# A change to a kernel

A Trainium2 kernel in Tile. Each change is traced through the code before it is run; then its result is given, and at the end why.

## The inputs

The reference program's inputs, by name, type and shape:

~~~text
x: float32 [8, 112, 512]
ctx_2048: float32 [8, 375, 512]
L0_attn_W_K: float32 [16, 128, 512]
L0_attn_W_Q: float32 [16, 128, 512]
L0_attn_W_V: float32 [16, 128, 512]
L0_attn_W_O: float32 [512, 2048]
L0_xattn_Wq: float32 [512, 512]
L0_xattn_Wk: float32 [512, 512]
L0_xattn_Wv: float32 [512, 512]
L0_ffn_gate_w: float32 [8, 512]
L0_ffn_expert_gate: float32 [8, 352, 512]
L0_ffn_expert_up: float32 [8, 352, 512]
L0_ffn_expert_down: float32 [8, 512, 352]
L0_ffn_shared_gate: float32 [704, 512]
L0_ffn_shared_up: float32 [704, 512]
L0_ffn_shared_down: float32 [512, 704]
~~~

## The kernel

This version passes the check below.

~~~python
from contextlib import ExitStack
import concourse.bass as bass
import concourse.tile as tile
from concourse import mybir
from concourse._compat import with_exitstack
F32 = mybir.dt.float32
I32 = mybir.dt.int32
AF = mybir.ActivationFunctionType
ALU = mybir.AluOpType
AX = mybir.AxisListType
P = 128
B, S, D = 8, 112, 512
NT = B * S
TT = NT // P
SP = P - S
ND = D // P
HALF = NT // 2
H, DH = 16, 128
GH = 4
NG = H // GH
M, MC = 375, 125
NM = M // MC
XH, XD = 32, 16
GW = 32
VW = 32
E, TOPK, FF = 8, 2, 352
FCH = ((0, 128), (128, 128), (256, 96))
SH = 704
SL = 128
NS = (NT * TOPK - E) // SL + E
LN_EPS, RMS_EPS = 1e-5, 1e-6
C_ID = 0
C_MASK = C_ID + P
C_TRI = C_MASK + S
C_EO = C_TRI + E * E
C_UP = C_EO + 2
C_STEP = C_UP + P
C_INC = C_STEP + TT
C_TILE = C_INC + E * E
C_SUM = C_TILE + NS
C_END = C_SUM + E
def seq(ap, b):
    if b:
        return ap[..., (b - 1) * P : (b - 1) * P + S]
    axes = " ".join("abcd"[: len(ap.shape) - 1])
    return ap.rearrange(f"{axes} (t i) -> {axes} t i", t=TT)[..., S:]
def like_seq(ap, b):
    if b:
        return ap
    axes = " ".join("abcd"[: len(ap.shape) - 1])
    return ap.rearrange(f"{axes} (t i) -> {axes} t i", t=TT)
@with_exitstack
def decoder_layer(
    ctx: ExitStack, tc: tile.TileContext, x, ctxT, wqk, wv_all, wo, wx, wgate, wsgu, wsd, wegu, wed_a, wed_b, consts, out
):
    nc = tc.nc
    PSUM = bass.MemoryType.PSUM
    cpool = ctx.enter_context(tc.tile_pool(name="const", bufs=1))
    dpool = ctx.enter_context(tc.tile_pool(name="dram", bufs=1, space=bass.MemoryType.DRAM))
    xpool = ctx.enter_context(tc.tile_pool(name="resid", bufs=1))
    xn3pool = ctx.enter_context(tc.tile_pool(name="normed3", bufs=1))
    lnpool = ctx.enter_context(tc.tile_pool(name="ln", bufs=2))
    wpool = ctx.enter_context(tc.tile_pool(name="weights", bufs=3))
    mm = ctx.enter_context(tc.tile_pool(name="mm", bufs=4, space=PSUM))
    sc = ctx.enter_context(tc.tile_pool(name="sc", bufs=4, space=PSUM))
    attention = ctx.enter_context(ExitStack())
    xnpool = attention.enter_context(tc.tile_pool(name="normed", bufs=1))
    ctxpool = attention.enter_context(tc.tile_pool(name="ctx", bufs=2))
    cst = cpool.tile([P, C_END], F32, name="cst")
    ident = cst[:, C_ID : C_ID + P]
    mask = cst[:S, C_MASK : C_MASK + S]
    tri = cst[:, C_TRI : C_TRI + E * E]
    eps_ln = cpool.tile([P, 1], F32, name="eps_ln")
    nc.vector.memset(eps_ln, LN_EPS)
    eps_rms = cpool.tile([P, 1], F32, name="eps_rms")
    nc.vector.memset(eps_rms, RMS_EPS)
    xs = []
    for t in range(TT):
        r = xpool.tile([P, D], F32, name=f"x{t}")
        (nc.scalar if t % 2 else nc.sync).dma_start(out=r, in_=x[t * P : (t + 1) * P, :])
        xs.append(r)
    nc.gpsimd.dma_start(out=cst, in_=consts)
    gw = cpool.tile([P, ND, GW], F32, name="gw")
    ones = cpool.tile([P, P], F32, name="ones")
    nc.vector.memset(ones, 1.0)
    zeros = cpool.tile([P, D], F32, name="zeros")
    nc.gpsimd.memset(zeros, 0.0)
    slots = dpool.tile([NS * SL, D], F32, name="slots")
    routed = dpool.tile([NS * SL, D], F32, name="routed")
    def psum(pool, name):
        return pool.tile([P, 512], F32, tag=pool.name, name=name)
    def load_w(pool, src, name):
        t = pool.tile([P, 4, 512], F32, tag="w", name=name)
        nc.sync.dma_start(out=t, in_=src)
        return t
    def load_ctx(b):
        t = ctxpool.tile([P, ND, M], F32, name=f"ctx{b}", tag="ctx")
        with tc.issue_after(first_weights):
            nc.sync.dma_start(out=t, in_=ctxT[b])
        return t
    def ln_begin(name):
        return lnpool.tile([P, TT, 2], F32, tag="mv", name=f"mv_{name}")
    def ln_stats(mv, t):
        st = lnpool.tile([P, 6], F32, tag="st", name="st")
        nc.vector.bn_stats(st, xs[t])
        nc.vector.bn_aggr(mv[:, t, :], st)
    def ln_rstd(mv, lo, hi):
        rs = lnpool.tile([P, TT], F32, tag="rs", name="rs")
        nc.scalar.activation(rs[:, lo:hi], mv[:, lo:hi, 1], AF.Sqrt, bias=eps_ln)
        nc.vector.reciprocal(rs[:, lo:hi], rs[:, lo:hi])
        return rs
    def ln_normed(mv, rs, t):
        xn = lnpool.tile([P, D], F32, tag="xn", name="xn")
        nc.vector.tensor_scalar(xn, xs[t], mv[:, t, 0:1], rs[:, t : t + 1], ALU.subtract, ALU.mult)
        return xn
    def ln_apply(mv, rs, t, xnT):
        xn = ln_normed(mv, rs, t)
        pt = psum(mm, "ln_t")
        for c in range(ND):
            nc.tensor.transpose(pt[:, c * P : (c + 1) * P], xn[:, c * P : (c + 1) * P], ident)
        nc.scalar.copy(xnT[:, :, t * P : (t + 1) * P], pt.rearrange("p (c s) -> p c s", c=ND))
    xn1 = xnpool.tile([P, ND, NT], F32, tag="xnT", name="xn1")
    mv1 = ln_begin("1")
    def norm1(lo, hi):
        for t in range(lo, hi):
            ln_stats(mv1, t)
        return [ln_rstd(mv1, lo, hi)] * (hi - lo)
    rs1 = norm1(0, 2) + norm1(2, 4)
    for t in range(4):
        ln_apply(mv1, rs1[t], t, xn1)
    mv2 = ln_begin("2")
    with ExitStack() as sa:
        wvpool = sa.enter_context(tc.tile_pool(name="weights_vo", bufs=3))
        qkp = sa.enter_context(tc.tile_pool(name="qk", bufs=1))
        vp = sa.enter_context(tc.tile_pool(name="v", bufs=TT))
        v0p = sa.enter_context(tc.tile_pool(name="v0", bufs=2))
        sp = sa.enter_context(tc.tile_pool(name="soft", bufs=3))
        zp = sa.enter_context(tc.tile_pool(name="z", bufs=1))
        def softmax(b, qT, kT, q0):
            ps = psum(sc, "s")
            for h in range(GH):
                nc.tensor.matmul(
                    like_seq(ps[:S, h * S : (h + 1) * S], b),
                    qT[:, h, (b - 1) * P : (b - 1) * P + S] if b else q0[:, h, :],
                    seq(kT[:, h, :], b),
                    start=True,
                    stop=True,
                )
            s = sp.tile([S, GH, S], F32, tag="s", name="s", bufs=5)
            nc.vector.tensor_tensor(
                s,
                ps[:S, : GH * S].rearrange("q (h p) -> q h p", h=GH),
                mask[:, None, :].to_broadcast([S, GH, S]),
                ALU.add,
            )
            mx = sp.tile([S, GH], F32, tag="mx", name="mx")
            nc.vector.tensor_reduce(mx, s, AX.X, ALU.max)
            nc.vector.tensor_tensor(s, s, mx[:, :, None].to_broadcast([S, GH, S]), ALU.subtract)
            nc.scalar.activation(s, s, AF.Exp, scale=float(DH) ** -0.5)
            sm = sp.tile([S, GH], F32, tag="sm", name="sm")
            nc.vector.tensor_reduce(sm, s, AX.X, ALU.add)
            nc.vector.reciprocal(sm, sm)
            nc.gpsimd.tensor_tensor(s, s, sm[:, :, None].to_broadcast([S, GH, S]), ALU.mult)
            return s
        def turn(s):
            pt = psum(sc, "pT")
            for h in range(GH):
                nc.tensor.transpose(pt[:S, h * S : (h + 1) * S], s[:, h, :], ident[:S, :S])
            sT = sp.tile([S, GH, S], F32, tag="sT", name="sT")
            nc.scalar.copy(sT, pt[:S, : GH * S].rearrange("p (h q) -> p h q", h=GH))
            return sT
        def weighted(b, sT, v, zT):
            pz = psum(sc, "z")
            for h in range(GH):
                nc.tensor.matmul(
                    pz[:, h * S : (h + 1) * S],
                    v[:S, h * DH : (h + 1) * DH],
                    sT[:, h, :],
                    start=True,
                    stop=True,
                )
            nc.vector.tensor_copy(
                seq(zT, b), like_seq(pz[:, : GH * S].rearrange("p (h q) -> p h q", h=GH), b)
            )
        for g in range(NG):
            if g == 0:
                wq, wk = (wpool.tile([P, 4, 512], F32, tag="w", name=f"w{i}_0") for i in range(2))
                for h in range(GH):
                    for i, w in enumerate((wq, wk)):
                        nc.sync.dma_start(out=w[:, h, :], in_=wqk[i, g][:, h, :])
            else:
                wq, wk = (load_w(wpool, wqk[i, g], f"w{i}_{g}") for i in range(2))
            wv = load_w(wvpool, wv_all[g], f"w2_{g}")
            wog = wvpool.tile([P, 4, 512], F32, tag="w", name=f"wo_{g}")
            load = nc.sync.dma_start(out=wog, in_=wo[g])
            if g == 0:
                first_weights = load.ins
                with tc.issue_after(first_weights):
                    nc.sync.dma_start(out=gw, in_=wgate)
                    nc.sync.dma_start(
                        out=slots.rearrange("(j p) d -> p j d", p=P),
                        in_=zeros[:, None, :].to_broadcast([P, NS, D]),
                    )
            qT = qkp.tile([P, GH, NT], F32, tag="qT", name="qT")
            kT = qkp.tile([P, GH, NT], F32, tag="kT", name="kT")
            zT = zp.tile([P, GH, NT], F32, tag="zT", name="zT")
            for half in range(2):
                cols = bass.ds(half * HALF, HALF)
                for h in range(GH):
                    if g == 0 and half == 0 and h == 1:
                        rs1 = norm1(4, TT)
                        for t in range(4, TT):
                            ln_apply(mv1, rs1[t - 4], t, xn1)
                    for w, dst, copy in ((wq, qT, nc.scalar.copy), (wk, kT, nc.vector.tensor_copy)):
                        ps = psum(mm, "qk")
                        for c in range(ND):
                            nc.tensor.matmul(
                                ps[:, :HALF],
                                w[:, h, c * P : (c + 1) * P],
                                xn1[:, c, cols],
                                start=(c == 0),
                                stop=(c == ND - 1),
                            )
                        copy(dst[:, h, cols], ps[:, :HALF])
            soft, turned, vals = {}, {}, {}
            vals[0] = v0p.tile([S, GH * DH], F32, tag="v0", name="v0")
            def value(t):
                ps = psum(mm, "v")
                for c in range(ND):
                    nc.tensor.matmul(
                        ps, xn1[:, c, t * P : (t + 1) * P], wv[:, c, :], start=(c == 0), stop=(c == ND - 1)
                    )
                vals[t + 1] = vp.tile([P, GH * DH], F32, tag="v", name="v")
                nc.scalar.copy(vals[t + 1], ps)
                nc.sync.dma_start(out=vals[0][t * SP : (t + 1) * SP, :], in_=vals[t + 1][S:, :])
            def project_o(t):
                ps = psum(mm, "o")
                for h in range(GH):
                    nc.tensor.matmul(
                        ps,
                        zT[:, h, t * P : (t + 1) * P],
                        wog[:, h, :],
                        start=(h == 0),
                        stop=(h == GH - 1),
                    )
                nc.vector.tensor_tensor(xs[t], ps, xs[t], ALU.add)
                if g == NG - 1:
                    ln_stats(mv2, t)
            q0 = vp.tile([P, GH, S], F32, tag="q0", name="q0", bufs=1)
            nc.gpsimd.tensor_copy(like_seq(q0, 0), seq(qT, 0))
            for i, b in enumerate((1, 0, 2, 3, 4)):
                soft[b] = softmax(b, qT, kT, q0)
                value(i)
            for i in (5, 6):
                value(i)
            for b in (1, 0):
                turned[b] = turn(soft.pop(b))
            for b in range(1, B):
                if b + 4 < B:
                    soft[b + 4] = softmax(b + 4, qT, kT, q0)
                if b + 1 < B:
                    turned[b + 1] = turn(soft.pop(b + 1))
                weighted(b, turned.pop(b), vals.pop(b), zT)
                if b == 2:
                    weighted(0, turned.pop(0), vals.pop(0), zT)
                elif b > 2:
                    project_o(b - 3)
            project_o(TT - 2)
            project_o(TT - 1)
    mv3 = ln_begin("3")
    xn2 = xnpool.tile([P, ND, NT], F32, tag="xnT", name="xn2")
    xn3 = xn3pool.tile([P, ND, NT], F32, name="xn3")
    with ExitStack() as xa:
        kvp = xa.enter_context(tc.tile_pool(name="kv", bufs=2))
        v1p = xa.enter_context(tc.tile_pool(name="v1", bufs=1))
        krp = xa.enter_context(tc.tile_pool(name="kraw", bufs=1))
        qp = xa.enter_context(tc.tile_pool(name="xq", bufs=2))
        qtp = xa.enter_context(tc.tile_pool(name="xqT", bufs=2))
        ep = xa.enter_context(tc.tile_pool(name="exp", bufs=5))
        otp = xa.enter_context(tc.tile_pool(name="oT", bufs=2))
        o0p = xa.enter_context(tc.tile_pool(name="oT0", bufs=1))
        op = xa.enter_context(tc.tile_pool(name="xo", bufs=2))
        wxk, wxv, wxq = (load_w(wpool, wx[i], f"wx{i}") for i in range(3))
        ctxs = {0: load_ctx(0)}
        rawk, rawq, keys, queries, turned = {}, {}, {}, {}, {}
        values = [v1p.tile([MC, NM, XH, VW], F32, name=f"v1_{i}") for i in range(2)]
        for v in values:
            nc.gpsimd.memset(v[:, :, :, XD:], 0.0)
            nc.gpsimd.memset(v[:, :, :, XD : XD + 1], 1.0)
        def head_squares(ps, n, dst, sums):
            nc.scalar.copy(dst, ps[:n, :])
            sq = krp.tile([P, 512], F32, tag="sq", name="sq", bufs=2)
            nc.gpsimd.tensor_tensor(sq[:n], dst, dst, ALU.mult)
            nc.vector.tensor_reduce(sums, sq[:n].rearrange("p (h d) -> p h d", h=XH), AX.X, ALU.add)
        def rms_scale(t):
            nc.scalar.activation(t, t, AF.Sqrt, bias=eps_rms[: t.shape[0]], scale=1.0 / XD)
            nc.vector.reciprocal(t, t)
        def project_k(b, m):
            if m == 0:
                rawk[b] = (
                    krp.tile([MC, NM, 512], F32, tag="kraw", name="kraw"),
                    krp.tile([MC, NM, XH], F32, tag="kss", name="kss"),
                )
            k, ss = rawk[b]
            ps = psum(mm, "k")
            for c in range(ND):
                nc.tensor.matmul(
                    ps[:MC, :],
                    ctxs[b][:, c, m * MC : (m + 1) * MC],
                    wxk[:, c, :],
                    start=(c == 0),
                    stop=(c == ND - 1),
                )
            head_squares(ps, MC, k[:, m, :], ss[:, m, :])
        def project_v(b, m):
            ps = psum(mm, "xv")
            for c in range(ND):
                nc.tensor.matmul(
                    ps[:MC, :],
                    ctxs[b][:, c, m * MC : (m + 1) * MC],
                    wxv[:, c, :],
                    start=(c == 0),
                    stop=(c == ND - 1),
                )
            nc.vector.tensor_copy(
                values[b % 2][:, m, :, :XD], ps[:MC, :].rearrange("p (h d) -> p h d", h=XH)
            )
        def project_q(t):
            q = qp.tile([P, 512], F32, tag="q", name="q")
            ss = qp.tile([P, XH], F32, tag="qss", name="qss")
            ps = psum(mm, "q")
            for c in range(ND):
                nc.tensor.matmul(
                    ps,
                    xn2[:, c, t * P : (t + 1) * P],
                    wxq[:, c, :],
                    start=(c == 0),
                    stop=(c == ND - 1),
                )
            head_squares(ps, P, q, ss)
            rawq[t] = (q, ss)
        def normed_q(t):
            q, qss = rawq.pop(t)
            rms_scale(qss)
            q3 = q.rearrange("p (h d) -> p h d", h=XH)
            nc.vector.tensor_tensor(q3, q3, qss[:, :, None].to_broadcast([P, XH, XD]), ALU.mult)
            pt = psum(mm, "qT")
            for c in range(ND):
                nc.tensor.transpose(pt[:, c * P : (c + 1) * P], q[:, c * P : (c + 1) * P], ident)
            nc.scalar.copy(xn2[:, :, t * P : (t + 1) * P], pt.rearrange("p (c s) -> p c s", c=ND))
        def spread_q(b):
            queries[b] = qtp.tile([P, ND, 2, S], F32, tag="qT2", name="qT2")
            for e in range(2):
                nc.vector.tensor_scalar(
                    like_seq(queries[b][:, :, e, :], b),
                    seq(xn2, b),
                    cst[:, C_EO + e : C_EO + e + 1],
                    None,
                    ALU.mult,
                )
        def normed_k(b):
            k, kss = rawk.pop(b)
            rms_scale(kss.rearrange("p m h -> p (m h)"))
            keys[b] = kvp.tile([P, ND, M], F32, tag="kT2", name="kT2")
            for m in range(NM):
                k3 = k[:, m, :].rearrange("p (h d) -> p h d", h=XH)
                nc.vector.tensor_tensor(
                    k3, k3, kss[:, m, :, None].to_broadcast([MC, XH, XD]), ALU.mult
                )
                pt = psum(mm, "kT")
                for c in range(ND):
                    nc.tensor.transpose(
                        pt[:, c * MC : (c + 1) * MC], k[:, m, c * P : (c + 1) * P], ident[:MC, :MC]
                    )
                nc.scalar.copy(
                    keys[b][:, :, m * MC : (m + 1) * MC],
                    pt[:, : ND * MC].rearrange("p (c s) -> p c s", c=ND),
                )
        def exp_scores(b, cp, m):
            e = ep.tile([MC, 2, 4, 2, S], F32, tag="e", name="e")
            strips = [psum(sc, f"xs{j}") for j in range(4)]
            for ci in range(2):
                for j in range(4):
                    rows = slice(32 * j, 32 * j + 32)
                    nc.tensor.matmul(
                        strips[j][:MC, ci * 2 * S : (ci + 1) * 2 * S],
                        keys[b][rows, 2 * cp + ci, m * MC : (m + 1) * MC],
                        queries[b][rows, 2 * cp + ci, :, :],
                        start=True,
                        stop=True,
                    )
            for j in range(4):
                nc.scalar.activation(
                    e[:, :, j, :, :].rearrange("p c e s -> p c (e s)"),
                    strips[j][:MC, : 4 * S].rearrange("p (c f) -> p c f", c=2),
                    AF.Exp,
                    scale=float(XD) ** -0.5,
                )
            return e
        def weigh(b, cp, es):
            ps = psum(mm, "pv")
            v = values[b % 2]
            for g in range(4):
                for m in range(NM):
                    for j in range(4):
                        h = 4 * g + j
                        nc.tensor.matmul(
                            ps[VW * j : VW * (j + 1), g * S : (g + 1) * S],
                            v[:, m, 16 * cp + h, :],
                            es[m][:, h // 8, (h % 8) // 2, h % 2, :],
                            start=(m == 0),
                            stop=(m == NM - 1),
                        )
            if cp == 0:
                if b == 0:
                    turned[0] = o0p.tile([P, 2, 4, S], F32, name="oT0")
                else:
                    turned[b] = otp.tile([P, 2, 4, P], F32, tag="oT", name="oT")
                    nc.gpsimd.tensor_copy(
                        turned[b][:, :, :, S:], turned[0][:, :, :, (b - 1) * SP : b * SP]
                    )
            nc.vector.tensor_copy(
                turned[b][:, cp, :, :S], ps[:, : 4 * S].rearrange("p (g s) -> p g s", g=4)
            )
        def attend(t):
            oT = turned.pop(t + 1)
            for cp in range(2):
                ps = psum(mm, "o_t")
                for g in range(4):
                    nc.tensor.transpose(ps[:, g * P : (g + 1) * P], oT[:, cp, g, :], ident)
                o = ps.rearrange("p (h d) -> p h d", h=16)
                r = op.tile([P, 16, 1], F32, tag="r", name="r")
                nc.vector.reciprocal(r, o[:, :, XD : XD + 1])
                w = op.tile([P, 16, XD], F32, tag="t", name="t")
                nc.vector.tensor_tensor(w, o[:, :, :XD], r.to_broadcast([P, 16, XD]), ALU.mult)
                half = xs[t][:, cp * 256 : (cp + 1) * 256]
                nc.gpsimd.tensor_tensor(half, half, w.rearrange("p h d -> p (h d)"), ALU.add)
            ln_stats(mv3, t)
        for m in range(NM):
            project_k(0, m)
        for lo, hi in ((0, 4), (4, TT)):
            rs2 = ln_rstd(mv2, lo, hi)
            for t in range(lo, hi):
                ln_apply(mv2, rs2, t, xn2)
                if t >= 1:
                    project_q(t - 1)
                if t >= 2:
                    normed_q(t - 2)
        project_q(TT - 1)
        normed_q(TT - 2)
        project_v(0, 0)
        normed_k(0)
        project_v(0, 1)
        normed_q(TT - 1)
        spread_q(0)
        project_v(0, 2)
        pending = None
        for b in range(B):
            for cp in range(2):
                es = []
                for m in range(NM):
                    es.append(exp_scores(b, cp, m))
                    if m == 0 and pending is not None:
                        weigh(*pending)
                    if m == 1 and cp == 0 and b >= 2:
                        attend(b - 2)
                    if b + 1 < B:
                        if cp == 0:
                            if m == 0:
                                ctxs[b + 1] = load_ctx(b + 1)
                            project_k(b + 1, m)
                        else:
                            project_v(b + 1, m)
                pending = (b, cp, es)
            if b + 1 < B:
                spread_q(b + 1)
                if b == 5:
                    rs3 = ln_rstd(mv3, 0, 4)
                normed_k(b + 1)
                if b == 5:
                    for t in range(4):
                        ln_apply(mv3, rs3, t, xn3)
        weigh(*pending)
        attend(TT - 1)
    attention.close()
    with ExitStack() as ff:
        ep = ff.enter_context(tc.tile_pool(name="experts", bufs=1))
        shp = ff.enter_context(tc.tile_pool(name="shared", bufs=1))
        gp = ff.enter_context(tc.tile_pool(name="silu", bufs=2))
        rp = ff.enter_context(tc.tile_pool(name="route", bufs=1))
        tp = ff.enter_context(tc.tile_pool(name="slot", bufs=2))
        hidden = shp.tile([P, 6, NT], F32, name="hidden")
        wex = ep.tile([P, E, ND, 2 * FF], F32, name="wex")
        def load_shared(i):
            w = load_w(wpool, wsgu[i], f"sw{i}")
            return w.rearrange("p c (i k f) -> p c i k f", i=2, k=2)
        def shared_chunk(i, half, w):
            cols = bass.ds(half * HALF, HALF)
            both = []
            for k, pool in ((0, mm), (1, sc))[: 2 if i < 5 else 1]:
                ps = psum(pool, "gu")
                for c in range(ND):
                    nc.tensor.matmul(
                        ps[:, :HALF], w[:, c, i % 2, k, :], xn3[:, c, cols], start=(c == 0), stop=(c == ND - 1)
                    )
                both.append(ps[:, :HALF])
            n = P
            if i == 5:
                n = P // 2
                both = [both[0][:n], both[0][n:]]
            g = gp.tile([P, HALF], F32, tag="g", name="g")
            nc.scalar.activation(g[:n], both[0], AF.Silu)
            nc.vector.tensor_tensor(hidden[:n, i, cols], g[:n], both[1], ALU.mult)
        def route():
            part = rp.tile([P, NT], F32, name="part")
            for half, copy in ((0, nc.scalar.copy), (1, nc.vector.tensor_copy)):
                cols = bass.ds(half * HALF, HALF)
                pl = psum(mm, "lgT")
                for c in range(ND):
                    nc.tensor.matmul(
                        pl[GW * c : GW * (c + 1), :HALF], gw[:, c, :], xn3[:, c, cols], start=True, stop=True
                    )
                copy(part[:, cols], pl[:, :HALF])
            ps = psum(mm, "lg")
            for t in range(TT):
                nc.tensor.matmul(
                    ps[:, t * E : (t + 1) * E],
                    part[:, t * P : (t + 1) * P],
                    cst[:, C_SUM : C_SUM + E],
                    start=True,
                    stop=True,
                )
            red = rp.tile([P, TT], F32, name="red")
            p = rp.tile([P, TT, E], F32, name="prob")
            lg = ps[:, : TT * E].rearrange("p (b e) -> p b e", b=TT)
            full = [P, TT, E, E]
            def per_token(t):
                return t[:, :, None].to_broadcast([P, TT, E])
            nc.vector.tensor_reduce(red, lg, AX.X, ALU.max)
            nc.vector.tensor_tensor(p, lg, per_token(red), ALU.subtract)
            nc.scalar.activation(p, p, AF.Exp)
            tot = rp.tile([P, TT], F32, name="tot")
            nc.vector.tensor_reduce(tot, p, AX.X, ALU.add)
            nc.vector.reciprocal(tot, tot)
            nc.vector.tensor_tensor(p, p, per_token(tot), ALU.mult)
            other = p[:, :, None, :].to_broadcast(full)
            own = p[:, :, :, None].to_broadcast(full)
            above = rp.tile(full, F32, name="above")
            equal = rp.tile(full, F32, name="equal")
            nc.vector.tensor_tensor(above, other, own, ALU.is_gt)
            nc.vector.tensor_tensor(equal, other, own, ALU.is_equal)
            flat = equal.rearrange("p b i j -> p b (i j)")
            nc.vector.tensor_tensor(flat, flat, tri[:, None, :].to_broadcast([P, TT, E * E]), ALU.mult)
            nc.vector.tensor_tensor(above, above, equal, ALU.add)
            rank = rp.tile([P, TT, E], F32, name="rank")
            nc.vector.tensor_reduce(rank, above, AX.X, ALU.add)
            chosen = rp.tile([P, TT, E], F32, name="chosen")
            nc.vector.tensor_scalar(chosen, rank, float(TOPK), None, ALU.is_lt)
            before = psum(mm, "before")
            count = psum(mm, "count")
            c2 = chosen.rearrange("p b e -> p (b e)")
            nc.tensor.matmul(before[:, : TT * E], cst[:, C_UP : C_UP + P], c2, start=True, stop=True)
            nc.tensor.matmul(count[:, : TT * E], ones, c2, start=True, stop=True)
            run = rp.tile([P, TT + 1, E], F32, name="run")
            nc.vector.memset(run[:, 0, :], 0.0)
            for t in range(TT):
                nc.vector.tensor_tensor(run[:, t + 1, :], run[:, t, :], count[:, t * E : (t + 1) * E], ALU.add)
            steps = rp.tile([P, E, TT], F32, name="steps")
            nc.vector.tensor_tensor(
                steps,
                run[:, TT, :, None].to_broadcast([P, E, TT]),
                cst[:, None, C_STEP : C_STEP + TT].to_broadcast([P, E, TT]),
                ALU.is_gt,
            )
            tiles = rp.tile([P, E], F32, name="tiles")
            nc.vector.tensor_reduce(tiles, steps, AX.X, ALU.add)
            sums = rp.tile([P, E, E], F32, name="sums")
            nc.vector.tensor_tensor(
                sums,
                tiles[:, None, :].to_broadcast([P, E, E]),
                cst[:, C_INC : C_INC + E * E].rearrange("p (i j) -> p i j", i=E),
                ALU.mult,
            )
            ends = rp.tile([P, E], F32, name="ends")
            nc.vector.tensor_reduce(ends, sums, AX.X, ALU.add)
            first = rp.tile([P, E], F32, name="first")
            nc.vector.tensor_tensor(first, ends, tiles, ALU.subtract)
            slot = rp.tile([P, TT, E], F32, name="slot")
            nc.vector.tensor_tensor(
                slot, before[:, : TT * E].rearrange("p (b e) -> p b e", b=TT), run[:, :TT, :], ALU.add
            )
            nc.vector.scalar_tensor_tensor(
                slot, first[:, None, :].to_broadcast([P, TT, E]), float(SL), slot, ALU.mult, ALU.add
            )
            at = rp.tile([P, TOPK, TT], I32, name="at")
            share = rp.tile([P, TOPK, TT], F32, name="share")
            for k in range(TOPK):
                mine = rp.tile([P, TT, E], F32, name=f"mine{k}")
                nc.vector.scalar_tensor_tensor(mine, rank, float(k), slot, ALU.is_equal, ALU.mult)
                nc.vector.tensor_reduce(red, mine, AX.X, ALU.add)
                nc.vector.tensor_copy(at[:, k, :], red)
            for t in range(TT):
                scatter(t, at)
            past = rp.tile([1, NS, E], F32, name="past")
            nc.vector.tensor_tensor(
                past,
                ends[:1, None, :].to_broadcast([1, NS, E]),
                cst[:1, C_TILE : C_TILE + NS, None].to_broadcast([1, NS, E]),
                ALU.is_le,
            )
            of = rp.tile([1, NS], F32, name="of")
            nc.vector.tensor_reduce(of, past, AX.X, ALU.add)
            expert = rp.tile([1, NS], I32, name="expert")
            nc.vector.tensor_scalar(expert, of, float(E - 1), None, ALU.min)
            for k in range(TOPK):
                mine = rp.tile([P, TT, E], F32, name=f"prob{k}")
                nc.vector.scalar_tensor_tensor(mine, rank, float(k), p, ALU.is_equal, ALU.mult)
                nc.vector.tensor_reduce(share[:, k, :], mine, AX.X, ALU.add)
            nc.vector.tensor_tensor(tot, share[:, 0, :], share[:, 1, :], ALU.add)
            nc.vector.tensor_scalar(tot, tot, 1e-20, None, ALU.add)
            nc.vector.reciprocal(tot, tot)
            nc.vector.tensor_tensor(share, share, tot[:, None, :].to_broadcast([P, TOPK, TT]), ALU.mult)
            return at, share, expert
        scattered = []
        rows = []
        def normed_row(t):
            pool, tag = ((tp, "xt"), (tp, "y"), (lnpool, "xn"))[t // 2 % 3]
            r = pool.tile([P, D], F32, tag=tag, name=f"row{t}")
            nc.gpsimd.tensor_scalar(
                r, xs[t], mv3[:, t, 0:1], rs3s[t][:, t : t + 1], ALU.subtract, ALU.mult
            )
            rows.append(r)
        def scatter(t, at):
            if t >= 6:
                normed_row(t)
            for k in range(TOPK):
                i = nc.gpsimd.indirect_dma_start(
                    out=slots,
                    out_offset=bass.IndirectOffsetOnAxis(ap=at[:, k, t : t + 1], axis=0),
                    in_=rows[t],
                    in_offset=None,
                )
                for other in scattered:
                    tc.declare_no_dep(i.ins, other.ins, reason="no two rows have the same slot")
                scattered.append(i)
        def fetch(j, expert):
            xt = tp.tile([SL, D], F32, tag="xt", name="xt")
            nc.sync.dma_start(out=xt, in_=slots[j * SL : (j + 1) * SL, :])
            e = nc.sync.value_load(expert[:1, j : j + 1], min_val=0, max_val=E - 1)
            wd = wpool.tile([P, 4, 512], F32, tag="w", name="wd")
            nc.sync.dma_start(out=wd[:, 0:2, :], in_=wed_a[bass.ds(e, 1)].rearrange("o p c d -> (o p) c d"))
            nc.sync.dma_start(
                out=wd[: FCH[2][1], 2, :], in_=wed_b[bass.ds(e, 1)].rearrange("o p d -> (o p) d")
            )
            pt = psum(mm, "xt_t")
            for c in range(ND):
                nc.tensor.transpose(pt[:, c * SL : (c + 1) * SL], xt[:, c * P : (c + 1) * P], ident)
            xT = tp.tile([P, ND, SL], F32, tag="xT", name="xT")
            nc.scalar.copy(xT, pt.rearrange("p (c s) -> p c s", c=ND))
            return xT, wd
        def gate_up(j, xT, expert):
            e = nc.tensor.value_load(expert[:1, j : j + 1], min_val=0, max_val=E - 1)
            gu = [psum(sc, "gate"), psum(sc, "up")]
            for c in range(ND):
                for k in range(2):
                    nc.tensor.matmul(
                        gu[k][:, :FF],
                        xT[:, c, :],
                        wex[:, bass.ds(e, 1), c, k * FF : (k + 1) * FF].rearrange("p o f -> p (o f)"),
                        start=(c == 0),
                        stop=(c == ND - 1),
                    )
            g = tp.tile([SL, FF], F32, tag="sg", name="sg")
            nc.scalar.activation(g, gu[0][:, :FF], AF.Silu)
            h = tp.tile([SL, FF], F32, tag="sh", name="sh")
            nc.vector.tensor_tensor(h, g, gu[1][:, :FF], ALU.mult)
            return h
        def down(j, h, wd):
            pt = psum(mm, "h_t")
            hT = tp.tile([P, 3, SL], F32, tag="hT", name="hT")
            for i, (f0, fn) in enumerate(FCH):
                nc.tensor.transpose(pt[:fn, i * SL : (i + 1) * SL], h[:, f0 : f0 + fn], ident)
            nc.vector.tensor_copy(hT[:, :2, :], pt[:, : 2 * SL].rearrange("p (c s) -> p c s", c=2))
            nc.vector.tensor_copy(hT[: FCH[2][1], 2, :], pt[: FCH[2][1], 2 * SL : 3 * SL])
            ps = psum(mm, "y")
            for i, (_, fn) in enumerate(FCH):
                nc.tensor.matmul(
                    ps, hT[:fn, i, :], wd[:fn, i, :], start=(i == 0), stop=(i == len(FCH) - 1)
                )
            y = tp.tile([SL, D], F32, tag="y", name="y")
            nc.scalar.copy(y, ps)
            nc.sync.dma_start(out=routed[j * SL : (j + 1) * SL, :], in_=y)
        def finish(t, at, share):
            got = []
            for k in range(TOPK):
                r = tp.tile([P, D], F32, tag=("xt", "y")[k], name=f"got{k}")
                nc.gpsimd.indirect_dma_start(
                    out=r,
                    out_offset=None,
                    in_=routed,
                    in_offset=bass.IndirectOffsetOnAxis(ap=at[:, k, t : t + 1], axis=0),
                )
                got.append(r)
            ps = psum(mm, "ys")
            for i in range(6):
                n = P if i < 5 else P // 2
                nc.tensor.matmul(
                    ps, hidden[:n, i, t * P : (t + 1) * P], wsd_t[i // 3][:n, i % 3, :], start=(i == 0), stop=(i == 5)
                )
            nc.vector.tensor_tensor(xs[t], ps, xs[t], ALU.add)
            for k in range(TOPK):
                nc.vector.scalar_tensor_tensor(
                    xs[t], got[k], share[:, k, t : t + 1], xs[t], ALU.mult, ALU.add
                )
            nc.sync.dma_start(out=out[t * P : (t + 1) * P, :], in_=xs[t])
        sw = [load_shared(i) for i in range(3)]
        for e in range(E):
            nc.sync.dma_start(out=wex[:, e], in_=wegu[e])
        rs3b = ln_rstd(mv3, 4, TT)
        rs3s = [rs3] * 4 + [rs3b] * (TT - 4)
        shared_chunk(0, 0, sw[0])
        for t in range(4, TT):
            ln_apply(mv3, rs3b, t, xn3)
        for t in range(6):
            normed_row(t)
        shared_chunk(1, 0, sw[0])
        at, share, expert = route()
        for i, half in ((0, 1), (1, 1), *((i, half) for i in range(2, 6) for half in range(2))):
            shared_chunk(i, half, sw[i // 2])
        ready = {0: fetch(0, expert)}
        h = {}
        for j in range(NS + 1):
            if j + 1 < NS:
                ready[j + 1] = fetch(j + 1, expert)
            if j < NS:
                h[j] = gate_up(j, ready[j][0], expert)
            if j >= 1:
                down(j - 1, h.pop(j - 1), ready.pop(j - 1)[1])
        wsd_t = []
        for i in range(2):
            w = wpool.tile([P, 4, 512], F32, tag="w", name=f"wsd{i}")
            nc.sync.dma_start(out=w[:, :3, :], in_=wsd[:, 3 * i : 3 * i + 3, :])
            wsd_t.append(w)
        for t in range(TT):
            finish(t, at, share)
def _constants():
    import numpy as np
    c = np.zeros((P, C_END), np.float32)
    c[:, C_ID : C_ID + P] = np.eye(P)
    c[:S, C_MASK : C_MASK + S] = np.where(np.tril(np.ones((S, S))) > 0, 0.0, -1e10)
    c[:, C_TRI : C_TRI + E * E] = np.tril(np.ones((E, E)), -1).reshape(-1)
    c[:, C_EO] = (np.arange(P) // XD) % 2 == 0
    c[:, C_EO + 1] = (np.arange(P) // XD) % 2 == 1
    c[:, C_UP : C_UP + P] = np.triu(np.ones((P, P)), 1)
    c[:, C_STEP : C_STEP + TT] = SL * np.arange(TT)
    c[:, C_INC : C_INC + E * E] = np.tril(np.ones((E, E))).reshape(-1)
    c[:, C_TILE : C_TILE + NS] = np.arange(NS)
    c[:, C_SUM : C_SUM + E] = np.arange(P)[:, None] % GW == np.arange(E)
    return c
def kernel(**inputs):
    import numpy as np
    import concourse.bacc as bacc
    from concourse.bass_utils import run_bass_kernel_spmd
    a = {k: np.asarray(v) for k, v in inputs.items()}
    def rows_first(w):
        w = np.swapaxes(w, -1, -2)
        w = w.reshape(*w.shape[:-2], -1, P, w.shape[-1])
        return np.swapaxes(w, -3, -2)
    qkv = np.stack([a[f"L0_attn_W_{n}"].reshape(NG, GH * DH, D) for n in "QKV"])
    wo = a["L0_attn_W_O"].reshape(D, NG, GH * DH).transpose(1, 0, 2)
    kv = np.concatenate([a["L0_xattn_Wk"], a["L0_xattn_Wv"]], axis=0)
    wx = np.stack([kv[0::2], kv[1::2], a["L0_xattn_Wq"]])
    sg, su = (a[f"L0_ffn_shared_{n}"] for n in ("gate", "up"))
    sgu = np.stack([sg[:640].reshape(5, P, D), su[:640].reshape(5, P, D)], axis=1).reshape(10 * P, D)
    sgu = np.concatenate([sgu, sg[640:], su[640:], np.zeros((P, D), np.float32)]).reshape(3, 4 * P, D)
    sd = np.zeros((6 * P, D), np.float32)
    sd[:SH] = a["L0_ffn_shared_down"].T
    egu = np.concatenate([a["L0_ffn_expert_gate"], a["L0_ffn_expert_up"]], axis=1)
    ed = a["L0_ffn_expert_down"].transpose(0, 2, 1)
    arrays = {
        "x": np.concatenate([a["x"][1:], a["x"][0].reshape(TT, SP, D)], axis=1).reshape(NT, D),
        "ctxT": rows_first(a["ctx_2048"]),
        "wqk": rows_first(qkv[:2]).reshape(2, NG, P, ND, GH, DH).swapaxes(3, 4).reshape(2, NG, P, GH, D),
        "wv": rows_first(qkv[2]),
        "wo": rows_first(wo),
        "wx": rows_first(wx),
        "wgate": rows_first(np.pad(a["L0_ffn_gate_w"], ((0, GW - E), (0, 0)))),
        "wsgu": rows_first(sgu),
        "wsd": sd.reshape(6, P, D).transpose(1, 0, 2),
        "wegu": rows_first(egu),
        "wed_a": ed[:, :256].reshape(E, 2, P, D).transpose(0, 2, 1, 3),
        "wed_b": ed[:, 256:],
        "consts": _constants(),
    }
    arrays = {f"in_{k}": np.ascontiguousarray(v) for k, v in arrays.items()}
    nc = bacc.Bacc("TRN2", target_bir_lowering=False, num_devices=1)
    args = [
        nc.dram_tensor(k, v.shape, mybir.dt.from_np(v.dtype), kind="ExternalInput").ap()
        for k, v in arrays.items()
    ]
    out = nc.dram_tensor("out_x", (NT, D), F32, kind="ExternalOutput").ap()
    with tile.TileContext(nc) as tc:
        decoder_layer(tc, *args, out)
    r = run_bass_kernel_spmd(nc, [arrays], core_ids=[0])
    y = r.results[0]["out_x"].reshape(TT, P, D)
    return np.concatenate([y[:, S:].reshape(1, S, D), y[:, :S]], axis=0)
~~~

## The check

Each version is built for the chip and then run in the instruction-level simulator with its race detector on. The run must end, and the outputs must be finite and agree with the reference within bounds. A version can fail by a data race, a semaphore race, a deadlock, NaN or inf, wrong values, a read of memory that it has not written, or a refusal by the build. The simulator fills memory that was never written with NaN and refuses most reads of bytes that still belong to an earlier tile. Tile gives a tile its slot at its first write; tiles of one tag take their slots in the order in which the code first writes them, while other ready work may be reordered; a deadlock over slots is found when the kernel is built.

## Change 1, to the kernel above

~~~diff
--- before.py
+++ after.py
@@ -28,6 +28,7 @@
 SH = 704
 SL = 128
 NS = (NT * TOPK - E) // SL + E
+NS_MIN = NT * TOPK // SL
 LN_EPS, RMS_EPS = 1e-5, 1e-6
 C_ID = 0
 C_MASK = C_ID + P
@@ -37,7 +38,7 @@
 C_STEP = C_UP + P
 C_INC = C_STEP + TT
 C_TILE = C_INC + E * E
-C_SUM = C_TILE + NS
+C_SUM = C_TILE + NS + 2
 C_END = C_SUM + E
 def seq(ap, b):
     if b:
@@ -612,6 +613,14 @@
             nc.vector.tensor_reduce(of, past, AX.X, ALU.add)
             expert = rp.tile([1, NS], I32, name="expert")
             nc.vector.tensor_scalar(expert, of, float(E - 1), None, ALU.min)
+            n = NS + 2 - NS_MIN
+            last = ends[:1, E - 1 :].to_broadcast([1, n])
+            work = rp.tile([1, n], I32, name="work")
+            used = rp.tile([1, 2, n], F32, name="used")
+            for k in range(2):
+                c0 = C_TILE + NS_MIN - 2 * k
+                nc.vector.tensor_tensor(used[:, k, :], last, cst[:1, c0 : c0 + n], ALU.is_gt)
+            nc.vector.tensor_tensor(work, used[:, 0, :], used[:, 1, :], ALU.add)
             for k in range(TOPK):
                 mine = rp.tile([P, TT, E], F32, name=f"prob{k}")
                 nc.vector.scalar_tensor_tensor(mine, rank, float(k), p, ALU.is_equal, ALU.mult)
@@ -620,7 +629,7 @@
             nc.vector.tensor_scalar(tot, tot, 1e-20, None, ALU.add)
             nc.vector.reciprocal(tot, tot)
             nc.vector.tensor_tensor(share, share, tot[:, None, :].to_broadcast([P, TOPK, TT]), ALU.mult)
-            return at, share, expert
+            return at, share, expert, work
         scattered = []
         rows = []
         def normed_row(t):
@@ -658,9 +667,8 @@
             xT = tp.tile([P, ND, SL], F32, tag="xT", name="xT")
             nc.scalar.copy(xT, pt.rearrange("p (c s) -> p c s", c=ND))
             return xT, wd
-        def gate_up(j, xT, expert):
+        def gate_up(j, xT, expert, gu):
             e = nc.tensor.value_load(expert[:1, j : j + 1], min_val=0, max_val=E - 1)
-            gu = [psum(sc, "gate"), psum(sc, "up")]
             for c in range(ND):
                 for k in range(2):
                     nc.tensor.matmul(
@@ -670,23 +678,26 @@
                         start=(c == 0),
                         stop=(c == ND - 1),
                     )
+        def gated(gu):
             g = tp.tile([SL, FF], F32, tag="sg", name="sg")
             nc.scalar.activation(g, gu[0][:, :FF], AF.Silu)
             h = tp.tile([SL, FF], F32, tag="sh", name="sh")
             nc.vector.tensor_tensor(h, g, gu[1][:, :FF], ALU.mult)
             return h
-        def down(j, h, wd):
+        def turn_hidden(h):
             pt = psum(mm, "h_t")
             hT = tp.tile([P, 3, SL], F32, tag="hT", name="hT")
             for i, (f0, fn) in enumerate(FCH):
                 nc.tensor.transpose(pt[:fn, i * SL : (i + 1) * SL], h[:, f0 : f0 + fn], ident)
             nc.vector.tensor_copy(hT[:, :2, :], pt[:, : 2 * SL].rearrange("p (c s) -> p c s", c=2))
             nc.vector.tensor_copy(hT[: FCH[2][1], 2, :], pt[: FCH[2][1], 2 * SL : 3 * SL])
-            ps = psum(mm, "y")
+            return hT
+        def down(hT, wd, ps):
             for i, (_, fn) in enumerate(FCH):
                 nc.tensor.matmul(
                     ps, hT[:fn, i, :], wd[:fn, i, :], start=(i == 0), stop=(i == len(FCH) - 1)
                 )
+        def keep(j, ps):
             y = tp.tile([SL, D], F32, tag="y", name="y")
             nc.scalar.copy(y, ps)
             nc.sync.dma_start(out=routed[j * SL : (j + 1) * SL, :], in_=y)
@@ -724,18 +735,40 @@
         for t in range(6):
             normed_row(t)
         shared_chunk(1, 0, sw[0])
-        at, share, expert = route()
+        at, share, expert, work = route()
         for i, half in ((0, 1), (1, 1), *((i, half) for i in range(2, 6) for half in range(2))):
             shared_chunk(i, half, sw[i // 2])
         ready = {0: fetch(0, expert)}
-        h = {}
-        for j in range(NS + 1):
+        h, hT = {}, {}
+        gus = [[psum(sc, "gate"), psum(sc, "up")] for _ in range(2)]
+        ys = [psum(mm, "y") for _ in range(2)]
+        for j in range(NS_MIN):
+            ready[j + 1] = fetch(j + 1, expert)
+            gu = gus[j % 2]
+            gate_up(j, ready[j][0], expert, gu)
+            h[j] = gated(gu)
+            if j >= 1:
+                ps = ys[(j - 1) % 2]
+                down(turn_hidden(h.pop(j - 1)), ready.pop(j - 1)[1], ps)
+                keep(j - 1, ps)
+        for j in range(NS_MIN, NS + 2):
             if j + 1 < NS:
                 ready[j + 1] = fetch(j + 1, expert)
-            if j < NS:
-                h[j] = gate_up(j, ready[j][0], expert)
-            if j >= 1:
-                down(j - 1, h.pop(j - 1), ready.pop(j - 1)[1])
+            i = j - 2
+            gu = gus[j % 2] if j < NS else None
+            ps = ys[i % 2] if i >= NS_MIN - 1 else None
+            k = nc.tensor.value_load(work[:1, j - NS_MIN : j - NS_MIN + 1], min_val=0, max_val=2)
+            for arm in tc.Switch({mybir.EngineType.PE: k}, 3):
+                if arm == 2 and gu:
+                    gate_up(j, ready[j][0], expert, gu)
+                if arm >= 1 and ps is not None:
+                    down(hT[i], ready[i][1], ps)
+            if gu:
+                h[j] = gated(gu)
+            if j - 1 in h:
+                hT[j - 1] = turn_hidden(h.pop(j - 1))
+            if ps is not None:
+                keep(i, ps)
         wsd_t = []
         for i in range(2):
             w = wpool.tile([P, 4, 512], F32, tag="w", name=f"wsd{i}")
@@ -754,7 +787,7 @@
     c[:, C_UP : C_UP + P] = np.triu(np.ones((P, P)), 1)
     c[:, C_STEP : C_STEP + TT] = SL * np.arange(TT)
     c[:, C_INC : C_INC + E * E] = np.tril(np.ones((E, E))).reshape(-1)
-    c[:, C_TILE : C_TILE + NS] = np.arange(NS)
+    c[:, C_TILE : C_TILE + NS + 2] = np.arange(NS + 2)
     c[:, C_SUM : C_SUM + E] = np.arange(P)[:, None] % GW == np.arange(E)
     return c
 def kernel(**inputs):
~~~

### Trace

1. The diff, hunk by hunk.
 - `NS_MIN = NT * TOPK // SL` is a new constant.
 - `C_SUM = C_TILE + NS + 2` adds two columns to `cst`; the last host hunk fills them.
 - `route()` gains `work` (I32, [1, n]) and `used` (F32, [1, 2, n]) in `rp`, and returns `work`.
 - `gate_up` takes `gu` from its caller, and `gated` is split out.
 - `down` becomes `turn_hidden`, `down` and `keep`.
 - The driver makes `gus` (four `sc` tiles) and `ys` (two `mm` tiles), runs tiles 0 to 13 directly, then tiles from 14 under `tc.Switch` on PE. Tags touched: `w`, `xt`, `xT`, `sg`, `sh`, `hT`, `y`.

2. Constants. NT = 896, so NS = 1784 // 128 + 8 = 21 and NS_MIN = 14. `C_TILE` now spans 23 columns, filled by `np.arange(NS + 2)` with 0 to 22. All uses of `C_SUM` and `C_END` are symbolic, and the DRAM shape follows the array. C_END goes from 534 to 536 columns. This closes.

3. `work`. n = 21 + 2 - 14 = 9. For k = 0, c0 = C_TILE + 14, giving values 14 to 22. For k = 1, c0 = C_TILE + 12, giving 12 to 20. With j = 14 + idx, `used[0]` says that tile j is used and `used[1]` that tile j-2 is. `ends[:1, 7:]` is [1, 1], broadcast to [1, 9], and is the total tile count, written by the reduce above. The sum is 2 if j is used, 1 if only j-2 is, and 0 otherwise; tile j used implies j-2 used. The F32 sum goes to I32 exactly, since the Trainium skill's VectorE page says arithmetic is fp32 internally and exact below 2^24. All operands start at partition 0 in SBUF, so no quadrant hazard arises. `work` is written before `value_load` reads it, and its range 0..2 holds.

4. Is it sound to run tiles 0 to 13 without a test? The per-expert counts sum to 1792 = 14 * 128, so the sum of their ceilings is at least 14. Those tiles are always used. Closes.

5. Loop trips. At j = 0, `fetch(1)`, `gate_up(0)` and `gated` run. At j = 1, `down` of tile 0 goes to `ys[0]`. At j = 13, `fetch(14)` runs, h[13] is made, and `down(12)` goes to `ys[0]`. Left over: h = {13}, ready = {13, 14}.
 At j = 14, i = 12 and `ps` is None because 12 < 13; arm 2 runs `gate_up(14)`, arm 1 is empty, and hT[13] is made afterwards.
 At j = 15, i = 13, `ys[1]` is used; the total is above 13, so `down(13)` always runs.
 At j = 20, tile 20 is gated and `down(18)` is possible. At j = 21, `gu` is None, hT[20] is made, i = 19. At j = 22, i = 20, the work index is 8 and h is empty. `keep` covers 13 to 20, so every row of `routed` is written once. No key is missing.

6. Skipped arms: does `gated(gu)` read unwritten PSUM? `gus[0]` and `gus[1]` were fully written in columns :FF by tiles 12 and 13, and the tiles stay live to their last access. A skipped arm leaves an older gate product, finite and belonging to the same tile. `ys` likewise holds tiles 11 and 12, written over all 512 columns. The resulting rows of `routed` are for unused tiles, which `at` never indexes. The values remain right. An executed group starts with `start=(c == 0)`, and each tile owns its bank.

7. PSUM slots. `sc` has four banks, all taken by `gus`; the shared chunks used `sc` earlier, and each of their tiles has a finite last read. Nothing after the loop uses `sc`; `finish` uses `mm`. In `mm`, `ys` keeps two of four, leaving two for `xt_t` and `h_t`, each freed by one copy. The first writes of `ys` come in j = 1 and j = 2, outside any arm. Would a strict rotation stumble on the held slots? Tile takes slots from a free pool, so the held ones are passed over.

8. SBUF slots of tag `w` (three). `fetch(j + 1)` comes before the switch of trip j, and `down(j-2)` reads `ready[i][1]` inside it.
 - At j = 14, wd 13, 14 and 15 fill three slots.
 - At j = 15, `fetch(16)` wants a fourth while 13, 14 and 15 are live. Slot 13 is freed by `down(13)`, which is later in the code. Is this a cycle?
 - The `wd` DMAs of 16 wait for switch 15. Switch 15 needs xT(15), hT(13), wd(13), `gus[1]` read by `gated(13)`, and `ys[1]` read by `keep(11)`. None comes from wd(16).
 - The PE transposes of xt(16) need only the xt DMA, which precedes the `wd` DMAs on the sync queue. `keep(11)`'s store is also earlier there. The sync queue stalls until PE finishes switch 15, and PE needs nothing behind the stall.
 - It closes if the scheduler may place the switch before a ready-later DMA. Slots are allocated as work becomes ready and other ready work may be reordered, with a conditional scheduled as one unit. A unit that also forced all earlier code to be placed first would deadlock; the printed lines do not say so.
 - At j = 19, `fetch(20)` waits for `down(17)` in the same way. No fetch follows, and the `wsd` tiles take slots freed by later downs.

9. Other tags with two slots. xT: j and j+1. hT: hT[j-1] is written after the switch that read hT[j-2]. sg and sh: one tile is turned per trip, so h[j-1] and h[j]. y: one per `keep`, freed by its store. xt: freed by its transposes. None needs a third.

10. Waits inside arms. With arm 0, PE never reads wd(i), and a later `wd` or `wsd` load overwrites that slot. Is the first load complete? Release depends on all accessors, the loading DMA included, so the writer is waited for. Semaphore counts across unequal arms are Tile's; their code is left out. All arm contents run on PE, the engine that holds `k`; the arm's `value_load` of `expert` is on PE too.

11. Space, per partition: const 5,224 after the change; residual 14,336; xn3 14,336; ln 4,312; weights 24,576; wex 90,112; hidden 21,504; silu 3,584; route 10,800 + 36 + 72; slot 20,992. That totals 209,884 bytes. The Trainium skill's SBUF page gives about 208 KiB usable. About 2,900 remain before padding, and the growth is 116 bytes, or about 160 if padded to 32. Closes.

12. Weighing. The arithmetic, indices and stale reads close. The riskiest new access is the fourth live `wd` on three slots, written in code before the switch that frees one. It is closed by `down(hT[i], ready[i][1], ps)` needing nothing of that later load. The remaining doubt is a build deadlock should a switch bind earlier code, and after it the handling of unequal arms. The forecast is a pass.

Verdict before the run: it passes the check (chance of passing: 69 in 100).

### Result

The version passed the check. It also gave the right result on a Trainium2 chip.

## Why change 1 passed

A near version read memory that it had not written, or went out of bounds:

~~~text
RuntimeError: Attempt to read data for psum tensor gate_6142 (id: 662) accessed memory that's potentially conflicting with
  - gate_6000 (line 92, id: 652)
~~~

From that version to this one:

~~~diff
--- before.py
+++ after.py
@@ -741,11 +741,13 @@
         ready = {0: fetch(0, expert)}
         h, hT = {}, {}
+        gus = [[psum(sc, "gate"), psum(sc, "up")] for _ in range(2)]
+        ys = [psum(mm, "y") for _ in range(2)]
         for j in range(NS_MIN):
             ready[j + 1] = fetch(j + 1, expert)
-            gu = [psum(sc, "gate"), psum(sc, "up")]
+            gu = gus[j % 2]
             gate_up(j, ready[j][0], expert, gu)
             h[j] = gated(gu)
             if j >= 1:
-                ps = psum(mm, "y")
+                ps = ys[(j - 1) % 2]
                 down(turn_hidden(h.pop(j - 1)), ready.pop(j - 1)[1], ps)
                 keep(j - 1, ps)
@@ -754,6 +756,6 @@
                 ready[j + 1] = fetch(j + 1, expert)
             i = j - 2
-            gu = [psum(sc, "gate"), psum(sc, "up")] if j < NS else None
-            ps = psum(mm, "y") if i >= NS_MIN - 1 else None
+            gu = gus[j % 2] if j < NS else None
+            ps = ys[i % 2] if i >= NS_MIN - 1 else None
             k = nc.tensor.value_load(work[:1, j - NS_MIN : j - NS_MIN + 1], min_val=0, max_val=2)
             for arm in tc.Switch({mybir.EngineType.PE: k}, 3):
~~~

The riskiest spot is `gated(gu)`, and likewise `keep(i, ps)`: both read PSUM whichever arm PE takes, on every switch trip that has a `gu` or a `ps`, while there `gate_up` and `down` write only inside an arm. In the near version each trip made its own tiles with `gu = [psum(sc, "gate"), psum(sc, "up")]`. Where the arm skipped `gate_up`, no write reached the new tile, yet its bank had held an earlier one. The message names that pair: `gate_6142` was read over memory still belonging to `gate_6000`. The trip is not printed; it is likely two trips after the owner's, since `sc` has four banks and a trip takes two.

Here `gus` and `ys` are made once. Tiles 12 and 13 write both `gus` pairs over `:FF`, and tiles 11 and 12 write both `ys`, all before the first `tc.Switch`. A skipped arm therefore leaves older finite data of the same PSUM tile. The resulting `routed` rows belong to unused tiles, which `at` never indexes.

The deciding rule is the checker's, shown by the message: most reads of bytes still belonging to an earlier tile are refused, and this one was. No run of the near version on a chip is shown; this version gave the right result there.

The trace in hindsight. The forecast was right. Step 6 decided it: `gus` over `:FF` and `ys` in full are written by tiles 11 to 13, and skipped tiles yield rows nothing gathers. Step 7 is false in "each freed by one copy": `h_t` is read by two `tensor_copy` calls in `turn_hidden`. Step 8 is false in "need only the xt DMA": the transposes of tile 16 also need a free `mm` bank for `pt`. Step 8's placement of the switch, step 7's free pool and step 10's unequal arms rested on builder code left out. The successful build settles step 8's doubt over the fourth `wd`. The passing runs settle step 10 only for the arms taken, which are not printed.

To carry over. When a producer moves into a branch that may be skipped while its reader stays outside, check that all that the reader reads of the tile was written through the tile itself before the first branch, and that nothing uses results computed from its old contents.
